# A change to a kernel

A Trainium2 kernel in raw Bass. Each change is traced through the code before it is run; then its result is given, and at the end why.

## The inputs

From the reference program:

~~~python
kernel_name = 'mk_decoder_preln_d1_seqx_r4_a85ea0'
~~~

The reference program's inputs, by name, type and shape:

~~~text
x: float32 [16, 128, 256]
ctx_1024: float32 [16, 128, 256]
L0_attn_Wq: float32 [256, 1024]
L0_attn_Wk: float32 [256, 1024]
L0_attn_Wv: float32 [256, 1024]
L0_attn_Wr: float32 [1024, 256]
L0_xattn_w_q: float32 [256, 1024]
L0_xattn_w_k: float32 [256, 1024]
L0_xattn_w_v: float32 [256, 1024]
L0_xattn_w_o: float32 [1024, 256]
L0_ffn_w_in: float32 [1024, 256]
L0_ffn_w_out: float32 [256, 512]
L0_ffn_w1: float32 [1024, 256]
L0_ffn_w2: float32 [8, 256, 512]
L0_ffn_wg: float32 [2, 256]
L0_ffn_we: float32 [8, 256]
L0_ffn_gb: float32 [2]
L0_ffn_eb: float32 [8]
~~~

## The kernel

This version passes the check below. Parts that the changes do not touch are left out, as marked.

~~~python
from contextlib import ExitStack
import concourse.bass as bass
from concourse import mybir
F32 = mybir.dt.float32
F32R = mybir.dt.float32r
BF16 = mybir.dt.bfloat16
ACT = mybir.ActivationFunctionType
ALU = mybir.AluOpType
AX = mybir.AxisListType
P = 128
B, S, D = 16, 128, 256
HEADS, HD = 16, 64
INNER = HEADS * HD
HID = 512
GROUPS, PER_GROUP = 2, 4
NE = GROUPS * PER_GROUP
NG = GROUPS + NE
# ... lines 18 to 20 left out
SCALE = HD ** -0.5
TPG = 4
GT = TPG * P
NGRP = B // TPG
# ... lines 25 to 31 stand in the diff
FIN = 2
OUTS = NE // 2 + 1
def build(nc, x, ctxT, wq, wk, wv, wr, xq, xk, xv, xr, w1, win, wout, w2, wgate, bgate, out):
    ctx = ExitStack()
    with ctx:
        def sem(name):
            return ctx.enter_context(nc.semaphore(name))
        def sb(name, shape, dt=F32, stack=ctx):
            return stack.enter_context(nc.sbuf_tensor(name, shape, dt))
        def ps(name):
            return ctx.enter_context(nc.psum_tensor(name, [P, 2, 512], F32))
        xres = sb("xres", [P, B, D])
        stage = sb("stage", [P, STAGES, CHUNK])
        ident = sb("ident", [P, P])
        identb = sb("identb", [P, P], BF16)
        maskb = sb("maskb", [P, TPG, P], BF16)
# ... lines 48 to 51 left out
        mv = sb("mv", [P, TPG, 2])
        veps = sb("veps", [P, TPG])
        rstd = sb("rstd", [P, TPG])
        mhalf = sb("mhalf", [P, TPG])
        eps = sb("eps", [P, TPG])
        psS, psW, psT, psA = ps("psS"), ps("psW"), ps("psT"), ps("psA")
        x_in = [sem(f"x_in{g}") for g in range(NGRP)]
        stage_in = [sem(f"stage_in{k}") for k in range(STAGES)]
        gate_in, ctx_in = sem("gate_in"), sem("ctx_in")
        zeroed, consts, ffn_ones, ffn_consts = sem("zeroed"), sem("consts"), sem("ffn_ones"), sem("ffn_consts")
        w_hi, w_lo = sem("w_hi"), sem("w_lo")
        g_hi, g_lo = sem("g_hi"), sem("g_lo")
        c_hi, c_lo = sem("c_hi"), sem("c_lo")
# ... lines 65 to 75 stand in the diff
            sem("gate_mm"), sem("gate_biased"), sem("gate_T"), sem("gate_copied"), sem("gate_step"), sem("gate_exp"), sem("wse_done"))
        ab_mm, silu_done, h_done, h_hi, h_lo = (
            sem("ab_mm"), sem("silu_done"), sem("h_done"), sem("h_hi"), sem("h_lo"))
        out_mm, out_used, acc_done, fin_done = sem("out_mm"), sem("out_used"), sem("acc_done"), sem("fin_done")
        stored = [sem(f"stored{i}") for i in range(FIN)]
        def flat(ap):
            return ap.rearrange("p a b -> p (a b)")
# ... lines 83 to 86 left out
        def product(o, lhs, rhs, start, stop, **kw):
            (lh, ll), (rh, rl) = lhs, rhs
            nc.tensor.matmul(o, lh, rl, start=start, stop=False, **kw)
            nc.tensor.matmul(o, lh, rh, start=False, stop=False, **kw)
            return nc.tensor.matmul(o, ll, rh, start=False, stop=stop, **kw)
        def ln_stats(dve, g, row_g):
# ... lines 93 to 95 left out
            dve.sem_inc(bn_seen, 1)
            for t in range(TPG):
                nc.vector.bn_aggr(mv[:, t, :], bnst[:, t, :]).then_inc(mv_done, 1)
        def ln_rows(dve, g, row_g):
            dve.wait_ge(rstd_done, g + 1)
            if not (isinstance(g, int) and g == 0):
                dve.wait_ge(zT_mm, g * KT)
# ... lines 103 to 114 stand in the diff
                for t in range(TPG):
                    mm = nc.tensor.transpose(banks[:, k, t * P:(t + 1) * P], z[:, t, k * P:(k + 1) * P], ident[:])
                mm.then_inc(zT_mm, 1)
        def z_split_hi(act, g, banks):
            for k in range(KT):
                act.wait_ge(zT_mm, g * KT + k + 1)
                nc.scalar.activation(zhi[:, k, :], banks[:, k, :], ACT.Copy).then_inc(z_hi, 1)
        def z_split_lo(dve, g, banks):
            for k in range(KT):
                dve.wait_ge(z_hi, g * KT + k + 1)
# ... lines 125 to 131 stand in the diff
        def piece(n, shape):
            return stage[:, n % STAGES, 0:shape[1] * shape[2]].rearrange("p (a b) -> p a b", a=shape[1])
        def load(sp, n, src):
            if n >= STAGES:
                sp.wait_ge(w_lo, n - STAGES + 1)
            sp.dma_start(piece(n, src.shape), src).then_inc(stage_in[n % STAGES], 16)
        def weights_hi(act, n, dst, scale=1.0):
            act.wait_ge(stage_in[n % STAGES], 16 * (n // STAGES + 1))
            nc.scalar.activation(dst, piece(n, dst.shape), ACT.Copy, scale=scale).then_inc(w_hi, 1)
        def weights_lo(dve, n, dst, hi, scale=1.0):
# ... lines 142 to 144 left out
        def k_rows(w):
            return w.rearrange("(k p) n -> p k n", p=P)
        w2_rows = w2.rearrange("(k p) (e n) -> k p e n", p=P, e=NE)
        att = ExitStack()
        with att:
            def ab(name, shape, dt=F32):
                return sb(name, shape, dt, att)
            wh = [ab(f"w{n}_hi", [P, KT, INNER], F32R) for n in "qkv"]
# ... lines 153 to 170 stand in the diff
            pieces = [(k_rows(w), h[:], l[:], f) for w, h, l, f in
                      ((wq, wh[Q], wl[Q], SCALE), (wk, wh[K], wl[K], 1.0), (wv, wh[V], wl[V], 1.0), (wr, wo_hi, wo_lo, 1.0))]
            N_SELF = len(pieces)
            pieces += [(k_rows(xv), wh[V][:], wl[V][:], 1.0)]
            for c, r in ((lower, slice(0, HP)), (upper, slice(HP, PAIRS))):
                pieces += [(k_rows(xq)[:, :, c], wh[Q][:, :, c], wl[Q][:, :, c], SCALE),
# ... lines 177 to 186 stand in the diff
            @block.sync
            def _(sp):
                xv_ = x.rearrange("(g t p) d -> g p t d", p=P, t=TPG)
                sp.dma_start(xres[:, 0:TPG, :], xv_[0]).then_inc(x_in[0], 16)
                for n in range(3):
                    load(sp, n, pieces[n][0])
# ... lines 193 to 210 stand in the diff
                nc.gpsimd.memset(identb[:], 0.0).then_inc(zeroed, 1)
# ... lines 212 to 270 stand in the diff
                        act.wait_ge(gate_in, 32)
                        nc.scalar.activation(gws[0][:], graw[:], ACT.Copy).then_inc(g_hi, 1)
                def first_hi(n):
                    weights_hi(act, n, pieces[n][1], pieces[n][3])
                first_hi(Q)
# ... lines 276 to 312 stand in the diff
                    for i in range(2):
                        half = flat(xres[:, bass.ds((G - sub * NGRP) * TPG + 2 * i, 2), :])
                        r = nc.vector.tensor_tensor(half, psA[:, i, :], half, ALU.add)
                    r.then_inc(res_done, 1)
# ... lines 317 to 353 stand in the diff
                    if isinstance(G, int) and (G, j) == GATE_AT:
                        dve.wait_ge(g_hi, 1)
                        nc.vector.tensor_tensor(gws[1][:], graw[:], gws[0][:].bitcast(F32),
# ... lines 357 to 362 stand in the diff
                first_lo(Q)
# ... lines 364 to 392 stand in the diff
                    if jj == 0:
                        g = G + j // PAIRS
                        pe.wait_ge(z_lo, (g + 1) * KT)
                        if sub == 1:
                            pe.wait_ge(c_lo, g + 1 - NGRP)
# ... lines 398 to 406 stand in the diff
                            mm = product(psW[:, n, :], (wh[n][:, k, c], wl[n][:, k, c]), (hi[:, k, :], lo[:, k, :]),
                                         k == 0, k == KT - 1)
                        mm.then_inc(qk_mm, 1)
                def v_project(sub, half, t, bank):
                    hi, lo = (chi, clo) if sub == 1 else (zhi, zlo)
                    c = slice(half * HALF * HD, (half + 1) * HALF * HD)
                    r = slice(t * P, (t + 1) * P)
                    for k in range(KT):
                        mm = product(psW[:, bank, :], (hi[:, k, r], lo[:, k, r]), (wh[V][:, k, c], wl[V][:, k, c]),
                                     k == 0, k == KT - 1)
                    mm.then_inc(v_mm, 1)
# ... lines 418 to 496 stand in the diff
                z_transposes(pe, 0, psW)
                pe.wait_ge(w_lo, 1)
# ... lines 499 to 526 stand in the diff
            silu = fb("silu", [P, 2, GT])
            h = fb("h", [P, 2, GT])
            logitsT = fb("logitsT", [NG, GT])
            logits = fb("logits", [P, TPG, NG])
# ... lines 531 to 542 left out
            fin = fb("fin", [P, FIN, D])
            AB = [psS[:, 0, :], psS[:, 1, :], psW[:, 0, :], psW[:, 1, :]]
            OB = [psT[:, 0, :], psT[:, 1, :], psA[:, 0, :], psA[:, 1, :]]
            L0 = 2 * NGRP
# ... lines 547 to 555 stand in the diff
                for slot in stored:
                    sp.sem_inc(slot, 16)
                for i in range(STAGES, len(late)):
                    load(sp, N0 + i, late[i][0])
                with sp.Fori(0, NGRP) as g:
                    for t in range(TPG):
                        sp.wait_ge(fin_done, g * TPG + t + 1)
                        sp.dma_start(out[bass.ds((g * TPG + t) * P, P), :], fin[:, t % FIN, :]).then_inc(stored[t % FIN], 16)
                for slot in stored:
                    sp.wait_ge(slot, 16 * (B // FIN + 1))
            @block2.gpsimd
            def _(pool):
                nc.gpsimd.memset(earlier[:], 1.0).then_inc(ffn_ones, 1)
# ... lines 569 to 575 stand in the diff
                    if not first:
                        z_split_hi(act, g + L0, psS)
                    for m in range(MT):
                        act.wait_ge(ab_mm, g * MT + m + 1)
# ... lines 580 to 596 left out
            def _(dve):
# ... lines 598 to 673 left out
                def combine(g, t):
                    n0, a0 = g * TPG * OUTS + t * OUTS, (g * TPG + t + 1) * NE
                    chains = [fin[:, t % FIN, :], acc[:, t % 2, :]]
                    for c in range(OUTS - 1):
                        dve.wait_ge(out_mm, n0 + c + 1)
                        for i in range(2):
                            e = 2 * c + i
                            src, w, dst = OB[(t * OUTS + c) % 4][:, i * D:(i + 1) * D], wse[:, t, e:e + 1], chains[i]
# ... lines 682 to 697 left out
                def outputs(g, more=True):
# ... lines 699 to 705 left out
                    combine(g, 3)
                    if more:
                        z_split_lo(dve, g + 1 + L0, psS)
# ... lines 709 to 715 stand in the diff
                    outputs(g)
                    hidden(g + 1)
                    gating(g + 1)
                outputs(NGRP - 1, more=False)
            @block2.tensor
            def _(pe):
                def hidden(g):
                    pe.wait_ge(z_lo, (g + L0 + 1) * KT)
                    for k in range(KT):
                        mm = product(AB[2][0:NG, :], (gws[0][:, k, :], gws[1][:, k, :]), (zhi[:, k, :], zlo[:, k, :]),
                                     k == 0, k == KT - 1)
# ... lines 727 to 732 stand in the diff
                            pe.wait_ge(h_done, g * MT + m - 1)
                        for half in range(2):
                            c = slice(half * HID + (m % HT) * P, half * HID + (m % HT + 1) * P)
                            for k in range(KT):
                                if m == 0 and (half, k) == (1, KT - 1):
                                    pe.wait_ge(gate_biased, g + 1)
                                mm = product(AB[2 * (m % 2) + half], (ws[0][:, k, c], ws[1][:, k, c]),
                                             (zhi[:, k, :], zlo[:, k, :]), k == 0, k == KT - 1)
                        mm.then_inc(ab_mm, 1)
                        if m == 0:
                            for t in range(TPG):
                                mm = nc.tensor.transpose(AB[3][:, t * NG:(t + 1) * NG], logitsT[:, t * P:(t + 1) * P],
                                                         ident[0:NG, 0:NG])
                            mm.then_inc(gate_T, 1)
                def outputs(g, more=True):
                    for t in range(TPG):
                        r = slice(t * P, (t + 1) * P)
                        for c in range(OUTS):
                            n = t * OUTS + c
# ... lines 752 to 758 stand in the diff
                                    pe.wait_ge(h_lo, g * MT + MT)
                            back, place = (n - 4) // OUTS, (n - 4) % OUTS
                            if place == OUTS - 1:
                                pe.wait_ge(out_used, g * TPG + back + 2)
                            else:
                                pe.wait_ge(acc_done, (g * TPG + back + 1) * NE + 2 * place + 2)
                            for k in range(HT):
# ... lines 766 to 770 left out
                                mm = product(dst, lhs, rhs, k == 0, k == HT - 1)
                            mm.then_inc(out_mm, 1)
                        if t == 2 and more:
                            pe.wait_ge(h_done, (g + 1) * MT)
                            z_transposes(pe, g + 1 + L0, psS)
# ... lines 776 to 782 stand in the diff
                    hidden(g + 1)
                outputs(NGRP - 1, more=False)
def kernel(**inputs):
# ... lines 786 to 811 left out
~~~

## The check

Each version is built for the chip and then run in the instruction-level simulator with its race detector on. The run must end, and the outputs must be finite and agree with the reference within bounds. A version can fail by a data race, a semaphore race, a deadlock, NaN or inf, wrong values, a read of memory that it has not written, or a refusal by the build. The simulator fills memory that was never written with NaN and refuses most reads of bytes that still belong to an earlier tile. The race detector takes semaphore waits and drains, with what follows from them, as order. Queue order serves between TensorE's matmuls and transposes, except in the row-tile case below; on another engine it does not order a compute instruction's write after an earlier compute instruction's read, whatever the distance. It also counts as data races, when nothing orders them, two engines on one PSUM bank and 32-partition quadrant, reads included; two matmuls from different row tiles of one tiling mode into one bank and quadrant; and two Pool instructions in which different Q7 cores both read or both write the same 16 partitions, the cores being counted from each operand's start partition. A wait on an engine's compute instruction covers its earlier compute instructions. Most reads of SBUF or PSUM bytes last written under another tensor's name are refused, padding included.

## Change 1, to the kernel above

~~~diff
--- before.py
+++ after.py
@@ -25,7 +25,6 @@
 KT = D // P
 PAIRS = HEADS // 2
 HT = HID // P
-VP = HD + 1
 HALF = HEADS // 2
 CHUNK = KT * INNER
 STAGES = 3
@@ -65,11 +64,11 @@
         bn_done, bn_seen, mv_done, eps_done, rstd_done, z_done = (
             sem("bn_done"), sem("bn_seen"), sem("mv_done"), sem("eps_done"), sem("rstd_done"), sem("z_done"))
         zT_mm, z_hi, z_lo = sem("zT_mm"), sem("z_hi"), sem("z_lo")
-        qk_mm, q_done, k_done = sem("qk_mm"), sem("q_done"), sem("k_done")
-        v_mm, v_done = sem("v_mm"), sem("v_done")
-        s_mm, max_done, exp_done = sem("s_mm"), sem("max_done"), sem("exp_done")
-        pT_mm, pT0_done, pT1_done = sem("pT_mm"), sem("pT0_done"), sem("pT1_done")
-        av_mm, recip_done, o_done = sem("av_mm"), sem("recip_done"), sem("o_done")
+        qk_mm, q_hi, q_lo, k_hi, k_lo = sem("qk_mm"), sem("q_hi"), sem("q_lo"), sem("k_hi"), sem("k_lo")
+        v_mm, v_hi, v_lo = sem("v_mm"), sem("v_hi"), sem("v_lo")
+        s_mm, max_done, exp_done, recip_done, prob_done = (
+            sem("s_mm"), sem("max_done"), sem("exp_done"), sem("recip_done"), sem("prob_done"))
+        pT_mm, pT_hi, pT_lo = sem("pT_mm"), sem("pT_hi"), sem("pT_lo")
         oT_mm, oT_hi, oT_lo = sem("oT_mm"), sem("oT_hi"), sem("oT_lo")
         proj_mm, res_done = sem("proj_mm"), sem("res_done")
         gate_mm, gate_biased, gate_T, gate_copied, gate_step, gate_exp, wse_done = (
@@ -103,12 +102,11 @@
             for t in range(TPG):
                 nc.vector.tensor_scalar(z[:, t, :], row_tile(row_g, t), mv[:, t, 0:1], rstd[:, t:t + 1],
                                         ALU.subtract, ALU.mult).then_inc(z_done, 1)
-        def ln_scale(pool, first, end):
-            with pool.Fori(first, end) as g:
-                pool.wait_ge(mv_done, (g + 1) * TPG)
-                nc.gpsimd.tensor_tensor(veps[:], mv[:, :, 1], eps[:], ALU.add).then_inc(eps_done, 1)
-                pool.wait_ge(eps_done, g + 1)
-                nc.gpsimd.tensor_tensor(rstd[:], veps[:], mhalf[:], ALU.pow).then_inc(rstd_done, 1)
+        def ln_scale(pool, g):
+            pool.wait_ge(mv_done, (g + 1) * TPG)
+            nc.gpsimd.tensor_tensor(veps[:], mv[:, :, 1], eps[:], ALU.add).then_inc(eps_done, 1)
+            pool.wait_ge(eps_done, g + 1)
+            nc.gpsimd.tensor_tensor(rstd[:], veps[:], mhalf[:], ALU.pow).then_inc(rstd_done, 1)
         def z_transposes(pe, g, banks):
             pe.wait_ge(z_done, (g + 1) * TPG)
             for k in range(KT):
@@ -125,7 +123,6 @@
                 nc.vector.tensor_tensor(zlo[:, k, :], banks[:, k, :], zhi[:, k, :].bitcast(F32),
                                         ALU.subtract).then_inc(z_lo, 1)
         w1s = [sb(f"w1_{n}", [P, KT, 2 * HID], F32R) for n in ("hi", "lo")]
-        wins = [sb(f"win_{n}", [P, KT, 2 * HID], F32R) for n in ("hi", "lo")]
         graw = sb("graw", [P, KT, NG])
         gbias = sb("gbias", [NG, 1])
         gws = [sb(f"gw_{n}", [P, KT, NG], F32R) for n in ("hi", "lo")]
@@ -153,18 +150,18 @@
             wl = [ab(f"w{n}_lo", [P, KT, INNER], F32R) for n in "qkv"]
             wo_hi = ab("wo_hi", [P, PAIRS, D], F32R)
             wo_lo = ab("wo_lo", [P, PAIRS, D], F32R)
-            craw = ab("craw", [P, KT, GT])
+            craw = stage[:, 2, CHUNK // 2:].rearrange("p (k t) -> p k t", k=KT)
             chi = ab("chi", [P, KT, GT], F32R)
             clo = ab("clo", [P, KT, GT], F32R)
-            qk = ab("qk", [P, 2, 2, GT])
-            v = ab("v", [P, TPG, HEADS, VP])
-            nmax = ab("nmax", [P, 2, TPG])
-            prob = ab("prob", [P, 2, TPG, P])
-            probT = ab("probT", [P, 2, GT])
-            rsum = ab("rsum", [P, 2, TPG])
-            o = ab("o", [P, TPG, 2 * HD])
-            othi = ab("othi", [P, GT], F32R)
-            otlo = ab("otlo", [P, GT], F32R)
+            q = [ab(f"q_{n}", [P, GT], F32R) for n in ("hi", "lo")]
+            kd = [ab(f"kd_{n}", [P, TPG, 2, P], F32R) for n in ("hi", "lo")]
+            v = [ab(f"v_{n}", [P, TPG, INNER], F32R) for n in ("hi", "lo")]
+            nmax = ab("nmax", [P, TPG * 2])
+            prob = ab("prob", [P, TPG * 2, P])
+            psum_ = ab("psum", [P, TPG * 2])
+            rsum = ab("rsum", [P, TPG * 2])
+            pT = [ab(f"pT_{n}", [P, 2, GT], F32R) for n in ("hi", "lo")]
+            oT = [ab(f"oT_{n}", [P, 2, TPG, P], F32R) for n in ("hi", "lo")]
             Q, K, V = 0, 1, 2
             HC, HP = INNER // 2, PAIRS // 2
             lower, upper = slice(0, HC), slice(HC, INNER)
@@ -177,10 +174,17 @@
                            (k_rows(xk)[:, :, c], wh[K][:, :, c], wl[K][:, :, c], 1.0),
                            (k_rows(xr)[:, r, :], wo_hi[:, r, :], wo_lo[:, r, :], 1.0)]
             N_ATT = len(pieces)
-            pieces += [(k_rows(w1), w1s[0][:], w1s[1][:], 1.0), (k_rows(win), wins[0][:], wins[1][:], 1.0)]
-            SWAPS = {(NGRP - 1, 4): (4,), (NGRP - 1, 5): (5, 6, 7), (NGRP, 0): (8, 9, 10),
-                     (2 * NGRP - 1, 2): (11,), (2 * NGRP - 1, 3): (12,)}
+            pieces += [(k_rows(w1), w1s[0][:], w1s[1][:], 1.0)]
+            late_sources = [k_rows(win)] + [w2_rows[k] for k in range(HT)] + [k_rows(wout)]
+            SWAPS = {(NGRP - 1, 4): (4,), (NGRP - 1, 5): (5, 6), (NGRP - 1, 6): (7,), (NGRP, 0): (8, 9), (NGRP, 2): (10,),
+                     (2 * NGRP - 1, 3): (11,)}
+            assert len(pieces) == 12
+            STEPS = 2 * NGRP * PAIRS
             GATE_AT = (2 * NGRP - 1, 4)
+            N_CONST = 7
+            heads_ = [slice(h * HD, (h + 1) * HD) for h in range(2)]
+            def banks(ps_):
+                return flat(ps_[:]).rearrange("p (b h q) -> p b h q", b=TPG, h=2)
             def swaps(G, j):
                 return SWAPS.get((G, j), ()) if isinstance(G, int) else ()
             block = att.enter_context(nc.Block())
@@ -193,18 +197,21 @@
                 for g in range(1, NGRP):
                     sp.dma_start(xres[:, g * TPG:(g + 1) * TPG, :], xv_[g]).then_inc(x_in[g], 16)
                 ctx_v = ctxT.rearrange("(k p) t -> p k t", p=P)
-                sp.dma_start(craw[:], ctx_v[:, :, 0:GT]).then_inc(ctx_in, 16)
                 sp.dma_start(graw[:], k_rows(wgate)).then_inc(gate_in, 16)
                 sp.dma_start(gbias[:], bgate).then_inc(gate_in, 16)
-                for n in range(3, N_ATT):
+                load(sp, 3, pieces[3][0])
+                sp.wait_ge(w_lo, 3)
+                sp.dma_start(craw, ctx_v[:, :, 0:GT]).then_inc(ctx_in, 16)
+                for n in range(4, N_ATT):
                     load(sp, n, pieces[n][0])
                 for g in range(1, NGRP):
                     sp.wait_ge(c_lo, g)
-                    sp.dma_start(craw[:], ctx_v[:, :, g * GT:(g + 1) * GT]).then_inc(ctx_in, 16)
+                    sp.dma_start(craw, ctx_v[:, :, g * GT:(g + 1) * GT]).then_inc(ctx_in, 16)
+                sp.wait_ge(c_lo, NGRP)
                 for n in range(N_ATT, len(pieces)):
                     load(sp, n, pieces[n][0])
-                for n in range(len(pieces), len(pieces) + STAGES):
-                    load(sp, n, w2_rows[n - len(pieces)])
+                for i in range(STAGES):
+                    load(sp, len(pieces) + i, late_sources[i])
             @block.gpsimd
             def _(pool):
                 nc.gpsimd.memset(ident[:], 0.0).then_inc(zeroed, 1)
@@ -212,59 +219,80 @@
                 nc.gpsimd.memset(maskb[:], 0.0).then_inc(zeroed, 1)
                 nc.gpsimd.memset(mhalf[:], -0.5).then_inc(consts, 1)
                 nc.gpsimd.memset(eps[:], EPS).then_inc(consts, 1)
-                nc.gpsimd.memset(v[:, :, :, HD:VP], 1.0).then_inc(consts, 1)
+                for t in kd:
+                    nc.gpsimd.memset(t[:].bitcast(F32), 0.0).then_inc(consts, 1)
                 pool.wait_ge(zeroed, 3)
                 for m in (ident, identb):
                     nc.gpsimd.affine_select(out=m[:], in_=m[:], compare_op=ALU.not_equal, fill=1.0, base=0,
                                             pattern=[[-1, P]], channel_multiplier=1).then_inc(consts, 1)
                 nc.gpsimd.affine_select(out=maskb[:], in_=maskb[:], compare_op=ALU.is_ge, fill=MASK, base=0,
                                         pattern=[[0, TPG], [-1, P]], channel_multiplier=1).then_inc(consts, 1)
-                pool.wait_ge(consts, 6)
-                ln_scale(pool, 0, 2 * NGRP + 1)
+                pool.wait_ge(consts, N_CONST)
+                def step(G, j, after):
+                    s = G * PAIRS + j
+                    for i in range(2):
+                        pool.wait_ge(recip_done, 2 * s + i + 1)
+                        r = slice(i * TPG, (i + 1) * TPG)
+                        nc.gpsimd.tensor_tensor(prob[:, r, :], prob[:, r, :],
+                                                rsum[:, r].unsqueeze(2).broadcast_to([P, TPG, P]),
+                                                ALU.mult).then_inc(prob_done, 1)
+                    if j == 2:
+                        ln_scale(pool, G + 1)
+                ln_scale(pool, 0)
+                with pool.Fori(0, 2 * NGRP) as G:
+                    for j in range(PAIRS):
+                        step(G, j, 0)
             @block.scalar
             def _(act):
                 act.preload_act_table(ACT.Exp)
                 def split_context(cg):
                     act.wait_ge(ctx_in, (cg + 1) * 16)
-                    nc.scalar.activation(flat(chi[:]), flat(craw[:]), ACT.Copy).then_inc(c_hi, 1)
-                def q_copy(G, j):
-                    act.wait_ge(qk_mm, G * 2 * PAIRS + 2 * j + 1)
-                    nc.scalar.activation(qk[:, j % 2, Q, :], psW[:, Q, :], ACT.Copy).then_inc(q_done, 1)
-                def v_copy(G, half, t, bank):
+                    nc.scalar.activation(flat(chi[:]), flat(craw), ACT.Copy).then_inc(c_hi, 1)
+                def qk_split(G, j):
+                    n = G * PAIRS + j
+                    act.wait_ge(qk_mm, 2 * n + 1)
+                    nc.scalar.activation(q[0][:], psW[:, Q, :], ACT.Copy).then_inc(q_hi, 1)
+                    act.wait_ge(qk_mm, 2 * n + 2)
+                    for h, r in enumerate(heads_):
+                        nc.scalar.activation(kd[0][r, :, h, :], psW[r, K, :].rearrange("p (b k) -> p b k", b=TPG),
+                                             ACT.Copy).then_inc(k_hi, 1)
+                def v_split(G, half, t, bank):
                     act.wait_ge(v_mm, G * 2 * TPG + half * TPG + t + 1)
-                    nc.scalar.activation(v[:, t, half * HALF:(half + 1) * HALF, 0:HD],
-                                         psW[:, bank, :].rearrange("p (h d) -> p h d", d=HD), ACT.Copy).then_inc(v_done, 1)
-                def oT_split(s):
+                    nc.scalar.activation(v[0][:, t, half * HC:(half + 1) * HC], psW[:, bank, :], ACT.Copy).then_inc(v_hi, 1)
+                def pT_split(s):
+                    for i in range(2):
+                        act.wait_ge(pT_mm, 2 * s + i - 1)
+                        nc.scalar.activation(pT[0][:, i, :], psT[:, i, :], ACT.Copy).then_inc(pT_hi, 1)
+                def oT_split(s, parity):
                     act.wait_ge(oT_mm, s)
-                    nc.scalar.activation(othi[:], psT[:, 0, :], ACT.Copy).then_inc(oT_hi, 1)
+                    for h, r in enumerate(heads_):
+                        nc.scalar.activation(oT[0][r, parity, :, :], banks(psT)[r, :, h, :], ACT.Copy).then_inc(oT_hi, 1)
                 def step(G, j, after, first=False):
                     s = G * PAIRS + j
                     if not first:
-                        oT_split(s)
-                    for h in range(2):
-                        act.wait_ge(max_done, 2 * s + h + 1)
+                        pT_split(s)
+                    for i in range(2):
+                        act.wait_ge(max_done, 2 * s + i + 1)
                         if not first:
-                            act.wait_ge(pT_mm, 2 * s)
-                        for b in range(TPG):
-                            e = nc.scalar.activation(prob[:, h, b, :], psS[:, h, b * P:(b + 1) * P], ACT.Exp,
-                                                     bias=nmax[:, h, b:b + 1])
+                            act.wait_ge(pT_mm, 2 * s + i - 1)
+                        for n in range(i * TPG, (i + 1) * TPG):
+                            e = nc.scalar.activation(prob[:, n, :], flat(psS[:])[:, n * P:(n + 1) * P], ACT.Exp,
+                                                     bias=nmax[:, n:n + 1], accum_out=psum_[:, n:n + 1])
                         e.then_inc(exp_done, 1)
-                    act.wait_ge(pT_mm, 2 * s + 1)
-                    nc.scalar.activation(probT[:, 0, :], psT[:, 0, :], ACT.Copy).then_inc(pT0_done, 1)
                     if j + 1 < PAIRS or after < 2:
-                        q_copy(G, j + 1)
+                        qk_split(G, j + 1)
+                    if not first:
+                        oT_split(s, (j + 1) % 2)
                     if j < TPG:
-                        v_copy(G, 1, j, 0)
+                        v_split(G, 1, j, 0)
                     if j == PAIRS - 2:
                         z_split_hi(act, G + 1, psW)
                         if after == 1:
                             split_context(G + 1 - NGRP)
                     if j == PAIRS - 1 and after < 2:
                         for t in range(TPG):
-                            v_copy(G + 1, 0, t, t % 2)
+                            v_split(G + 1, 0, t, t % 2)
                     for n in swaps(G, j):
-                        if n == N_ATT - 1:
-                            act.wait_ge(proj_mm, NGRP * PAIRS)
                         _, hi, _, scale = pieces[n]
                         weights_hi(act, n, hi, scale)
                     if isinstance(G, int) and (G, j) == GATE_AT:
@@ -276,37 +304,58 @@
                 z_split_hi(act, 0, psW)
                 first_hi(K)
                 first_hi(V)
-                q_copy(0, 0)
+                qk_split(0, 0)
                 first_hi(N_SELF - 1)
                 for t in range(TPG):
-                    v_copy(0, 0, t, t % 2)
+                    v_split(0, 0, t, t % 2)
                 step(0, 0, 0, first=True)
+                step(0, 1, 0)
                 with act.Fori(0, NGRP - 1) as G:
-                    for j in range(1, PAIRS):
+                    for j in range(2, PAIRS):
                         step(G, j, 0)
-                    step(G + 1, 0, 0)
-                for j in range(1, PAIRS):
+                    for j in range(2):
+                        step(G + 1, j, 0)
+                for j in range(2, PAIRS):
                     step(NGRP - 1, j, 1)
-                step(NGRP, 0, 1)
+                for j in range(2):
+                    step(NGRP, j, 1)
                 with act.Fori(NGRP, 2 * NGRP - 1) as G:
-                    for j in range(1, PAIRS):
+                    for j in range(2, PAIRS):
                         step(G, j, 1)
-                    step(G + 1, 0, 1)
-                for j in range(1, PAIRS):
+                    for j in range(2):
+                        step(G + 1, j, 1)
+                for j in range(2, PAIRS):
                     step(2 * NGRP - 1, j, 2)
-                oT_split(2 * NGRP * PAIRS)
+                pT_split(STEPS)
+                oT_split(STEPS, 1)
             @block.vector
             def _(dve):
-                def k_copy(G, j):
-                    dve.wait_ge(qk_mm, G * 2 * PAIRS + 2 * j + 2)
-                    nc.vector.tensor_copy(qk[:, j % 2, K, :], psW[:, K, :]).then_inc(k_done, 1)
-                def oT_split(s):
-                    dve.wait_ge(oT_hi, s)
-                    nc.vector.tensor_tensor(otlo[:], psT[:, 0, :], othi[:].bitcast(F32),
-                                            ALU.subtract).then_inc(oT_lo, 1)
+                def qk_split(G, j):
+                    n = G * PAIRS + j
+                    dve.wait_ge(q_hi, n + 1)
+                    nc.vector.tensor_tensor(q[1][:], psW[:, Q, :], q[0][:].bitcast(F32), ALU.subtract).then_inc(q_lo, 1)
+                    for h, r in enumerate(heads_):
+                        dve.wait_ge(k_hi, 2 * n + h + 1)
+                        nc.vector.tensor_tensor(kd[1][r, :, h, :], psW[r, K, :].rearrange("p (b k) -> p b k", b=TPG),
+                                                kd[0][r, :, h, :].bitcast(F32), ALU.subtract).then_inc(k_lo, 1)
+                def v_split(G, half, t, bank):
+                    dve.wait_ge(v_hi, G * 2 * TPG + half * TPG + t + 1)
+                    c = slice(half * HC, (half + 1) * HC)
+                    nc.vector.tensor_tensor(v[1][:, t, c], psW[:, bank, :], v[0][:, t, c].bitcast(F32),
+                                            ALU.subtract).then_inc(v_lo, 1)
+                def pT_split(s):
+                    for i in range(2):
+                        dve.wait_ge(pT_hi, 2 * s + i - 1)
+                        nc.vector.tensor_tensor(pT[1][:, i, :], psT[:, i, :], pT[0][:, i, :].bitcast(F32),
+                                                ALU.subtract).then_inc(pT_lo, 1)
+                def oT_split(s, parity):
+                    for h, r in enumerate(heads_):
+                        dve.wait_ge(oT_hi, 2 * s + h - 1)
+                        nc.vector.tensor_tensor(oT[1][r, parity, :, :], banks(psT)[r, :, h, :],
+                                                oT[0][r, parity, :, :].bitcast(F32), ALU.subtract).then_inc(oT_lo, 1)
                 def split_context(cg):
                     dve.wait_ge(c_hi, cg + 1)
-                    nc.vector.tensor_tensor(flat(clo[:]), flat(craw[:]), flat(chi[:]).bitcast(F32),
+                    nc.vector.tensor_tensor(flat(clo[:]), flat(craw), flat(chi[:]).bitcast(F32),
                                             ALU.subtract).then_inc(c_lo, 1)
                 def residual(G, sub):
                     dve.wait_ge(proj_mm, (G + 1) * PAIRS)
@@ -317,37 +366,37 @@
                 def step(G, j, after, first=False, sub=0):
                     s = G * PAIRS + j
                     row_g = G + 1 - after * NGRP
-                    dve.wait_ge(s_mm, s + 1)
-                    for h in range(2):
-                        nc.vector.tensor_reduce(nmax[:, h, :], psS[:, h, :].rearrange("p (b k) -> p b k", k=P),
+                    for i in range(2):
+                        dve.wait_ge(s_mm, 2 * s + i + 1)
+                        nc.vector.tensor_reduce(nmax[:, i * TPG:(i + 1) * TPG], psS[:, i, :].rearrange("p (n k) -> p n k", k=P),
                                                 AX.X, ALU.max, negate=True).then_inc(max_done, 1)
                     if not first:
-                        oT_split(s)
-                    if j == 1:
+                        pT_split(s)
+                    if j == 2:
                         if after:
-                            dve.wait_ge(res_done, G + 2 - NGRP if isinstance(G, int) else NGRP)
+                            dve.wait_ge(res_done, (G + 2 - NGRP if isinstance(G, int) else NGRP) + 1)
                         ln_stats(dve, G + 1, row_g)
-                    dve.wait_ge(pT_mm, 2 * s + 2)
-                    nc.vector.tensor_copy(probT[:, 1, :], psT[:, 1, :]).then_inc(pT1_done, 1)
+                    for i in range(2):
+                        dve.wait_ge(exp_done, 2 * s + i + 1)
+                        r = slice(i * TPG, (i + 1) * TPG)
+                        nc.vector.reciprocal(rsum[:, r], psum_[:, r]).then_inc(recip_done, 1)
                     if j + 1 < PAIRS or after < 2:
-                        k_copy(G, j + 1)
-                    if j == 3:
+                        qk_split(G, j + 1)
+                    if j == 4:
                         ln_rows(dve, G + 1, row_g)
-                    av = [psS[:, h, 0:TPG * VP].rearrange("p (b d) -> p b d", d=VP) for h in range(2)]
-                    for h in range(2):
-                        dve.wait_ge(av_mm, 2 * s + h + 1)
-                        nc.vector.reciprocal(rsum[:, h, :], av[h][:, :, HD]).then_inc(recip_done, 1)
-                    for h in range(2):
-                        dve.wait_ge(recip_done, 2 * s + h + 1)
-                        n = nc.vector.tensor_tensor(o[:, :, h * HD:(h + 1) * HD], av[h][:, :, 0:HD],
-                                                    rsum[:, h, :].unsqueeze(2).broadcast_to([P, TPG, HD]), ALU.mult)
-                    n.then_inc(o_done, 1)
-                    if j == 0 and not first:
+                    if not first:
+                        oT_split(s, (j + 1) % 2)
+                    if j == 1 and not (isinstance(G, int) and G == 0):
                         residual(G - 1, sub)
+                    if j < TPG:
+                        v_split(G, 1, j, 0)
                     if j == PAIRS - 2:
                         z_split_lo(dve, G + 1, psW)
                         if after == 1:
                             split_context(G + 1 - NGRP)
+                    if j == PAIRS - 1 and after < 2:
+                        for t in range(TPG):
+                            v_split(G + 1, 0, t, t % 2)
                     for n in swaps(G, j):
                         _, hi, lo, scale = pieces[n]
                         weights_lo(dve, n, lo, hi, scale)
@@ -357,6 +406,7 @@
                                                 ALU.subtract).then_inc(g_lo, 1)
                 def first_lo(n):
                     weights_lo(dve, n, pieces[n][2], pieces[n][1], pieces[n][3])
+                dve.sem_inc(res_done, 1)
                 dve.wait_ge(x_in[0], 16)
                 ln_stats(dve, 0, 0)
                 ln_rows(dve, 0, 0)
@@ -364,29 +414,36 @@
                 z_split_lo(dve, 0, psW)
                 first_lo(K)
                 first_lo(V)
-                k_copy(0, 0)
+                qk_split(0, 0)
                 first_lo(N_SELF - 1)
+                for t in range(TPG):
+                    v_split(0, 0, t, t % 2)
                 for g in range(1, NGRP):
                     dve.wait_ge(x_in[g], 16)
                 step(0, 0, 0, first=True)
+                step(0, 1, 0)
                 with dve.Fori(0, NGRP - 1) as G:
-                    for j in range(1, PAIRS):
+                    for j in range(2, PAIRS):
                         step(G, j, 0)
-                    step(G + 1, 0, 0)
-                for j in range(1, PAIRS):
+                    for j in range(2):
+                        step(G + 1, j, 0)
+                for j in range(2, PAIRS):
                     step(NGRP - 1, j, 1)
-                step(NGRP, 0, 1, sub=0)
+                for j in range(2):
+                    step(NGRP, j, 1)
                 with dve.Fori(NGRP, 2 * NGRP - 1) as G:
-                    for j in range(1, PAIRS):
+                    for j in range(2, PAIRS):
                         step(G, j, 1)
-                    step(G + 1, 0, 1, sub=1)
-                for j in range(1, PAIRS):
+                    for j in range(2):
+                        step(G + 1, j, 1, sub=1)
+                for j in range(2, PAIRS):
                     step(2 * NGRP - 1, j, 2)
-                oT_split(2 * NGRP * PAIRS)
+                pT_split(STEPS)
+                oT_split(STEPS, 1)
                 residual(2 * NGRP - 1, 1)
             @block.tensor
             def _(pe):
-                pe.wait_ge(consts, 6)
+                pe.wait_ge(consts, N_CONST)
                 def qk_project(sub, G, j):
                     jj = j % PAIRS
                     sources = [(zhi, zlo), (chi, clo) if sub == 1 else (zhi, zlo)]
@@ -398,9 +455,9 @@
                     if jj % HP == 0:
                         pe.wait_ge(w_lo, (7 if jj == 0 else 10) if sub == 1 else 2)
                     if j == 1:
-                        pe.wait_ge(v_done, G * 2 * TPG + TPG)
+                        pe.wait_ge(v_lo, G * 2 * TPG + TPG)
                     elif 2 <= j <= TPG + 1:
-                        pe.wait_ge(v_done, G * 2 * TPG + TPG + j - 1)
+                        pe.wait_ge(v_lo, G * 2 * TPG + TPG + j - 1)
                     for n, (hi, lo) in enumerate(sources):
                         for k in range(KT):
                             c = slice(jj * P, (jj + 1) * P)
@@ -418,79 +475,76 @@
                 def v_first_half(sub, G):
                     for t in range(TPG):
                         if t < 2:
-                            pe.wait_ge((q_done, k_done)[t], G * PAIRS + 1)
+                            pe.wait_ge((q_lo, k_lo)[t], (t + 1) * (G * PAIRS + 1))
                         else:
-                            pe.wait_ge(v_done, G * 2 * TPG + t - 1)
+                            pe.wait_ge(v_lo, G * 2 * TPG + t - 1)
                         v_project(sub, 0, t, t % 2)
-                def oT_transposes(s):
-                    pe.wait_ge(o_done, s)
+                def scores(sub, s, first=False):
+                    pe.wait_ge(q_lo, s + 1)
+                    pe.wait_ge(k_lo, 2 * s + 2)
+                    for i in range(2):
+                        if not first:
+                            pe.wait_ge(exp_done, 2 * s + i - 1)
+                        if sub == 0:
+                            nc.tensor.matmul(psS[:, i, :], identb[:], maskb[:].rearrange("p a b -> p (a b)"),
+                                             start=True, stop=False, skip_group_check=True)
+                        for b in (2 * i, 2 * i + 1):
+                            c = slice(b * P, (b + 1) * P)
+                            mm = product(psS[:, i, (b % 2) * D:(b % 2 + 1) * D], tuple(t[:, c] for t in q),
+                                         tuple(flat(t[:, b, :, :]) for t in kd),
+                                         sub == 1, True, skip_group_check=True)
+                        mm.then_inc(s_mm, 1)
+                def p_transposes(s):
+                    for i in range(2):
+                        pe.wait_ge(prob_done, 2 * s + i - 1)
+                        for n in range(TPG):
+                            mm = nc.tensor.transpose(psT[:, i, n * P:(n + 1) * P], prob[:, i * TPG + n, :], ident[:])
+                        mm.then_inc(pT_mm, 1)
+                def weighted_values(s, j):
+                    c = slice(j * P, (j + 1) * P)
+                    for i in range(2):
+                        pe.wait_ge(pT_lo, 2 * s + i - 1)
+                        for b in (2 * i, 2 * i + 1):
+                            r = slice((b % 2) * D, (b % 2 + 1) * D)
+                            mm = product(psT[:, i, r], tuple(t[:, b, c] for t in v), tuple(t[:, i, r] for t in pT),
+                                         True, True, skip_group_check=True)
+                    mm.then_inc(oT_mm, 1)
+                def out_project(j, parity):
                     for t in range(TPG):
-                        mm = nc.tensor.transpose(psT[:, 0, t * P:(t + 1) * P], o[:, t, :], ident[:])
-                    mm.then_inc(oT_mm, 1)
-                def out_project(s, j, tiles):
-                    pe.wait_ge(oT_lo, s)
-                    for t in tiles:
-                        r = slice(t * P, (t + 1) * P)
-                        mm = product(psA[:, t // 2, (t % 2) * D:(t % 2 + 1) * D], (othi[:, r], otlo[:, r]),
+                        mm = product(psA[:, t // 2, (t % 2) * D:(t % 2 + 1) * D], tuple(o[:, parity, t, :] for o in oT),
                                      (wo_hi[:, j, :], wo_lo[:, j, :]), j == 0 and t % 2 == 0, j == PAIRS - 1,
                                      skip_group_check=True)
-                    if tiles[-1] == TPG - 1:
-                        mm.then_inc(proj_mm, 1)
-                def scores(sub, s, j):
-                    pe.wait_ge(q_done, s + 1)
-                    pe.wait_ge(k_done, s + 1)
-                    if sub == 0:
-                        for h in range(2):
-                            nc.tensor.matmul(psS[:, h, :], identb[:], maskb[:].rearrange("p a b -> p (a b)"),
-                                             start=True, stop=False, skip_group_check=True)
-                    q = j % 2
-                    for b in range(TPG):
-                        c = slice(b * P, (b + 1) * P)
-                        for h in range(2):
-                            r = slice(h * HD, (h + 1) * HD)
-                            mm = nc.tensor.matmul(psS[:, h, c], qk[r, q, Q, c], qk[r, q, K, c],
-                                                  start=sub == 1, stop=True, skip_group_check=True)
-                    mm.then_inc(s_mm, 1)
-                def step(sub, G, j, after, first=False):
+                    mm.then_inc(proj_mm, 1)
+                def step(sub, G, j, after, depth=2):
                     s = G * PAIRS + j
-                    if not first:
-                        oT_transposes(s)
-                    scores(sub, s, j)
+                    scores(sub, s, first=depth == 0)
+                    if depth > 0:
+                        if depth > 1:
+                            pe.wait_ge(oT_lo, 2 * s - 2)
+                        p_transposes(s)
                     if j + 1 < PAIRS:
                         qk_project(sub, G, j + 1)
                     elif after < 2:
                         qk_project(after, G, j + 1)
-                    if not first:
-                        pe.wait_ge(oT_lo, s)
-                    for h in range(2):
-                        pe.wait_ge(exp_done, 2 * s + h + 1)
-                        for b in range(TPG):
-                            mm = nc.tensor.transpose(psT[:, h, b * P:(b + 1) * P], prob[:, h, b, :], ident[:])
-                        mm.then_inc(pT_mm, 1)
-                    if not first:
+                    if depth > 0:
                         if j == 1:
-                            if not (isinstance(G, int) and G == 0):
-                                pe.wait_ge(res_done, G)
+                            pe.wait_ge(v_lo, G * 2 * TPG + TPG)
+                        if j == HP + 1:
+                            pe.wait_ge(v_lo, G * 2 * TPG + 2 * TPG)
+                        weighted_values(s, (j - 1) % PAIRS)
+                    if depth > 1:
+                        if j == 2:
+                            pe.wait_ge(res_done, G + 1)
                             pe.wait_ge(w_lo, 8 if sub == 1 else 4)
-                        if j == HP + 1 and sub == 1:
-                            pe.wait_ge(w_lo, N_ATT)
-                        out_project(s, (j - 1) % PAIRS, range(0, 2))
-                    if j % HP == 0:
-                        pe.wait_ge(v_done, G * 2 * TPG + (TPG if j == 0 else 2 * TPG))
-                    for h, done in enumerate((pT0_done, pT1_done)):
-                        pe.wait_ge(done, s + 1)
-                        for b in range(TPG):
-                            mm = nc.tensor.matmul(psS[:, h, b * VP:(b + 1) * VP], probT[:, h, b * P:(b + 1) * P],
-                                                  v[:, b, 2 * j + h, :], start=True, stop=True)
-                        mm.then_inc(av_mm, 1)
-                    if not first:
-                        out_project(s, (j - 1) % PAIRS, range(2, TPG))
+                        if j == HP + 2 and sub == 1:
+                            pe.wait_ge(w_lo, 11)
+                        out_project((j - 2) % PAIRS, j % 2)
                     if j < TPG:
-                        pe.wait_ge(q_done, s + 2)
+                        pe.wait_ge(q_lo, s + 2)
                         v_project(sub, 1, j, 0)
                     if j == PAIRS - 2:
-                        pe.wait_ge(q_done, s + 2)
-                        pe.wait_ge(k_done, s + 2)
+                        pe.wait_ge(q_lo, s + 2)
+                        pe.wait_ge(k_lo, 2 * (s + 2))
                         z_transposes(pe, G + 1, psW)
                     if j == PAIRS - 1 and after < 2:
                         v_first_half(after, G + 1)
@@ -499,28 +553,36 @@
                 qk_project(0, 0, 0)
                 pe.wait_ge(w_lo, 3)
                 v_first_half(0, 0)
-                step(0, 0, 0, 0, first=True)
+                step(0, 0, 0, 0, depth=0)
+                step(0, 0, 1, 0, depth=1)
                 with pe.Fori(0, NGRP - 1) as G:
-                    for j in range(1, PAIRS):
+                    for j in range(2, PAIRS):
                         step(0, G, j, 0)
-                    step(0, G + 1, 0, 0)
-                for j in range(1, PAIRS):
+                    for j in range(2):
+                        step(0, G + 1, j, 0)
+                for j in range(2, PAIRS):
                     step(0, NGRP - 1, j, 1)
-                step(1, NGRP, 0, 1)
+                for j in range(2):
+                    step(1, NGRP, j, 1)
                 with pe.Fori(NGRP, 2 * NGRP - 1) as G:
-                    for j in range(1, PAIRS):
+                    for j in range(2, PAIRS):
                         step(1, G, j, 1)
-                    step(1, G + 1, 0, 1)
-                for j in range(1, PAIRS):
+                    for j in range(2):
+                        step(1, G + 1, j, 1)
+                for j in range(2, PAIRS):
                     step(1, 2 * NGRP - 1, j, 2)
-                end = 2 * NGRP * PAIRS
-                oT_transposes(end)
-                out_project(end, PAIRS - 1, range(TPG))
+                pe.wait_ge(oT_lo, 2 * STEPS - 2)
+                p_transposes(STEPS)
+                out_project(PAIRS - 2, 0)
+                weighted_values(STEPS, PAIRS - 1)
+                pe.wait_ge(oT_lo, 2 * STEPS)
+                out_project(PAIRS - 1, 1)
         ffn = ExitStack()
         with ffn:
             def fb(name, shape, dt=F32):
                 return sb(name, shape, dt, ffn)
             wouts = [fb(f"wout_{n}", [P, HT, D], F32R) for n in ("hi", "lo")]
+            wins = [fb(f"win_{n}", [P, KT, 2 * HID], F32R) for n in ("hi", "lo")]
             w2s = [fb(f"w2_{n}", [P, HT, NE * D], F32R) for n in ("hi", "lo")]
             earlier = fb("earlier", [P, NE, NE])
             hids = [fb(f"hid_{n}", [P, 2 * HT, GT], F32R) for n in ("hi", "lo")]
@@ -547,9 +609,11 @@
             MT = 2 * HT
             GSTEPS = 19
             N0 = len(pieces)
-            late = [(w2_rows[k], *(w[:, k, :].rearrange("p (e n) -> p e n", e=NE) for w in w2s)) for k in range(HT)] + \
-                   [(k_rows(wout), wouts[0][:], wouts[1][:])]
-            LATE_AT = 1
+            parts = [(wins[0][:], wins[1][:])] + \
+                    [tuple(w[:, k, :].rearrange("p (e n) -> p e n", e=NE) for w in w2s) for k in range(HT)] + \
+                    [(wouts[0][:], wouts[1][:])]
+            late = [(src, *hl) for src, hl in zip(late_sources, parts)]
+            LATE_AT = 0
             block2 = ffn.enter_context(nc.Block())
             @block2.sync
             def _(sp):
@@ -569,7 +633,8 @@
                 pool.wait_ge(ffn_ones, 1)
                 nc.gpsimd.affine_select(out=earlier[:], in_=earlier[:], compare_op=ALU.is_gt, fill=0.0, base=0,
                                         pattern=[[1, NE], [-1, NE]], channel_multiplier=0).then_inc(ffn_consts, 1)
-                ln_scale(pool, 2 * NGRP + 1, 3 * NGRP)
+                with pool.Fori(2 * NGRP + 1, 3 * NGRP) as g:
+                    ln_scale(pool, g)
             @block2.scalar
             def _(act):
                 def group(g, first=False):
@@ -709,7 +774,7 @@
                 dve.sem_inc(acc_done, NE)
                 dve.sem_inc(out_used, 1)
                 dve.wait_ge(ffn_consts, 1)
-                dve.wait_ge(res_done, L0)
+                dve.wait_ge(res_done, L0 + 1)
                 hidden(0, first=True)
                 gating(0)
                 with dve.Fori(0, NGRP - 1) as g:
@@ -727,6 +792,8 @@
                     mm.then_inc(gate_mm, 1)
                     for m in range(MT):
                         ws = w1s if m < HT else wins
+                        if m == HT:
+                            pe.wait_ge(w_lo, N0 + 1)
                         if m == 1:
                             pe.wait_ge(gate_copied, g + 1)
                         if m >= 2:
@@ -752,7 +819,7 @@
                             shared = c == OUTS - 1
                             if t == 0:
                                 if c == 0:
-                                    pe.wait_ge(w_lo, N0 + HT)
+                                    pe.wait_ge(w_lo, N0 + 1 + HT)
                                     pe.wait_ge(h_lo, g * MT + HT)
                                 if shared:
                                     pe.wait_ge(w_lo, N0 + len(late))
@@ -776,7 +843,7 @@
                 pe.wait_ge(gate_in, 32)
                 pe.wait_ge(g_lo, 1)
                 pe.wait_ge(w_lo, N0)
-                pe.wait_ge(res_done, L0)
+                pe.wait_ge(res_done, L0 + 1)
                 hidden(0)
                 with pe.Fori(0, NGRP - 1) as g:
                     outputs(g)
~~~

### Trace

1. Hunks in order.
- Constants: `VP` goes.
- Semaphores: `q_hi/q_lo/k_hi/k_lo`, `v_hi/v_lo`, `prob_done`, `pT_hi/pT_lo` replace the copy semaphores.
- `ln_scale`: becomes a single trip.
- `wins`: moves to the `ffn` stack.
- att buffers: `craw` becomes the second half of stage slot 2; `q`, `kd`, `v`, `pT`, `oT` become hi/lo pairs.
- `pieces`/`SWAPS`: 12 pieces; swap places move to (NGRP-1,6), (NGRP,2) and (2*NGRP-1,3).
- SP: load order changes.
- Pool: memsets `kd`, scales `prob` by `rsum`, does `ln_scale` at j == 2.
- ACT and DVE: new splits; explicit steps now j = 0,1, loops run j from 2.
- PE: depth-2 pipeline over psS, psT, psA; new `w_lo` waits.
- FFN: `win` joins the late pieces, `LATE_AT = 0`, `res_done` offset by one.

2. Space. Shown common buffers: `xres` 16384, `stage` 3·2048·4 = 24576, `ident`, `identb`, `maskb` 1792, `w1s` 16384, small ones a few hundred. `z`, `zhi`, `zlo` are in left-out lines; their uses suggest 4096 + 8192. That gives about 71.9 KB. The att stack: six weights 49152, `wo` 16384, `chi/clo` 8192, `q` 4096, `kd` 8192, `v` 32768, `prob` 4096, `pT` 8192, `oT` 8192, statistics 96, in all 139360. The total is about 211284 bytes against about 208 KiB, the usable size the Trainium skill gives for a partition's SBUF after the scratch. It fits if those hidden sizes hold.

3. Does `craw` collide with staged pieces? Slot 2 holds pieces 2, 5, 8 and 11. Piece 2 fills 2048 words, and `sp.wait_ge(w_lo, 3)` precedes the first `craw` load. Pieces 5 and 8 use 2·512 = 1024 words, the first half. Piece 11 is full, behind `sp.wait_ge(c_lo, NGRP)`. The halves stay apart.

4. Scores. `kd` has the other head's rows zeroed, so contracting 128 rows of `q` against (h,k) columns gives both heads. Bank i holds b = 2i, 2i+1, 256 columns each. Rewriting psS bank i at step s waits `exp_done` 2s+i-1, the exp of step s-1 for that bank. In sub 1 the second `start=True` clears bits of a group already complete. At s = 0, `first` skips the wait, rightly.

5. `q` and `kd` are single buffers: can ACT overwrite them under `scores(s)`? `qk_split` waits `qk_mm` 2n+1 for n = s+1, and that projection follows `scores(s)` on PE. The `kd` memsets come before ACT's writes through `consts` (2 + 2 + 3 = 7 = `N_CONST`), PE and `qk_mm`. Whether the builder minds zeros memset as F32 and read as F32R is not stated by the Trainium skill.

6. prob and psT. Pool multiplies after `recip_done` 2s+i+1; PE waits `prob_done` 2s+i-1 at the next step; ACT's next exp waits `pT_mm` 2s+i-1. At s = 1: 1 and 2 in each case. `weighted_values` overwrites psT bank i only after `pT_lo` 2s+i-1, and `p_transposes` only after `oT_lo` 2s-2. ACT reading rows 64–127 while DVE reads rows 0–63 uses different quadrants, which the Trainium skill gives as safe within a bank. `oT` parity j % 2 at `out_project` matches (j'+1) % 2 of the step before.

7. v. Half 1 of group G+1 is written from step 0, while pair 7 of G is read at that same step. `v_project` follows `weighted_values` on PE and ACT waits `v_mm`, so the write comes later. PE waits `v_lo` 8G+4 at j = 1 and 8G+8 at j = 5, as the halves require.

8. residual. DVE seeds `res_done` with 1; PE at j = 2 waits G+1, which the seed plus G residuals meet. Step 1's residual waits `proj_mm` 8G; pair 7 of G-1 is projected at PE's step 1. No cycle.

9. Weight swaps: does each swap place get run with an integer G? NGRP = 16/4 = 4, PAIRS = 8, HP = 4. `swaps` is `SWAPS.get((G, j), ()) if isinstance(G, int) else ()`.
- Pieces 0–3 come from `first_hi`/`first_lo`: `w_lo` = 4.
- (3,4), (3,5), (3,6) lie in `for j in range(2, PAIRS): step(NGRP - 1, j, 1)`, integers: `w_lo` = 5, 7, 8.
- (4,0) lies in `for j in range(2): step(NGRP, j, 1)`, an integer: `w_lo` = 10.
- (4,2) holds piece 10. Integer group-4 steps are only j = 0 and 1. Step j = 2 of group 4 is traced inside `with act.Fori(NGRP, 2 * NGRP - 1) as G:`, and likewise for `dve`, where G is the loop variable. `isinstance(G, int)` is there precisely because of such values. `swaps` returns () and neither engine emits piece 10.
- (7,3) holds piece 11 and is an integer step.

10. Who waits for piece 10? PE's `step` has `if j == HP + 2 and sub == 1: pe.wait_ge(w_lo, 11)`, without an integer test. The loop `with pe.Fori(NGRP, 2 * NGRP - 1) as G: ... step(1, G, j, 1)` meets it at G = 4, j = 6. `w_lo` then stands at 10.

11. Can any other increment bring it to 11? `weights_lo` is called by `first_lo` (4 pieces), by `swaps`, and for late pieces in the second block. The next is piece 11 at DVE step (7,3). That step needs `s_mm` of group 7, which PE issues only after passing group 4, j = 6. ACT and DVE finish what PE has issued, then stop on the next counts, such as `v_mm`, `s_mm` or `qk_mm`. Nothing raises `w_lo`. The old table placed such swaps at (NGRP,0), which stayed an integer step; the change of the loop split to j = 2 lost the new place.

12. Earlier waits, briefly. SP's `load` of piece 10 needs `w_lo` 8, met at (3,6). PE's `w_lo` 7 at `qk_project(1, 3, 8)`, 8 at (4,2) and 10 at the projection of pair 4 are met. Overwrites are guarded: `wo` rows 0–3 at (3,6) follow `oT_mm` of that step, hence `out_project` of pair 3 at step 5.

13. Weighing. No earlier race or bad read follows from the printed lines; the space margin and the F32R zeros are the lesser risks. The lost swap is certain on every schedule. Forecast: PE will stop for ever at `pe.wait_ge(w_lo, 11)` in the first cross-attention group, with `w_lo` at 10, and the run will deadlock.

Verdict before the run: it deadlocks (chance of passing: 3 in 100).

### Result

The version deadlocked.

~~~text
DeadlockException: Deadlock detected!
simulate(): machine quiescent with 32 timeline(s) still parked — deadlock:
  core 0 I-1077: parked on SemWait { wait: SyncWait { sync_type: semaphore, id: 125, ant_name: Some("zT_mm"), wait_mode: sem_ge_reg, wait_value: None, wait_reg: Some("Activation_tmp_1074") }, receive_overhead_ns: 8 }
  core 0 I-222: parked on SemWait { wait: SyncWait { sync_type: semaphore, id: 139, ant_name: Some("recip_done"), wait_mode: sem_ge_reg, wait_value: None, wait_reg: Some("Pool_tmp_219") }, receive_overhead_ns: 35 }
  core 0 I-2359: parked on SemWait { wait: SyncWait { sync_type: semaphore, id: 126, ant_name: Some("z_hi"), wait_mode: sem_ge_reg, wait_value: None, wait_reg: Some("DVE_tmp_2356") }, receive_overhead_ns: 7 }
  core 0 I-4604: parked on SemWait { wait: SyncWait { sync_type: semaphore, id: 114, ant_name: Some("w_lo"), wait_mode: sem_ge_imm, wait_value: Some(11), wait_reg: None }, receive_overhead_ns: 29 }
[cut]
~~~

## Trying a fix

Steps 9 to 11 found it: I-4604 is PE parked on `w_lo` at 11, which only the lost piece 10 could supply. A repair needs an integer place after pair 7's self-attention `out_project`; (NGRP, 1) qualifies, its `v_split` waiting on PE's later `v_mm`.

~~~diff
--- before.py
+++ after.py
@@ -177,5 +177,5 @@
             pieces += [(k_rows(w1), w1s[0][:], w1s[1][:], 1.0)]
             late_sources = [k_rows(win)] + [w2_rows[k] for k in range(HT)] + [k_rows(wout)]
-            SWAPS = {(NGRP - 1, 4): (4,), (NGRP - 1, 5): (5, 6), (NGRP - 1, 6): (7,), (NGRP, 0): (8, 9), (NGRP, 2): (10,),
+            SWAPS = {(NGRP - 1, 4): (4,), (NGRP - 1, 5): (5, 6), (NGRP - 1, 6): (7,), (NGRP, 0): (8, 9), (NGRP, 1): (10,),
                      (2 * NGRP - 1, 3): (11,)}
             assert len(pieces) == 12
~~~

Step (4, 1) is traced with an integer G on ACT and DVE, so `w_lo` reaches 11 before PE's wait at (4, 6), and 12 at (7, 3). The load of piece 10 needs only `w_lo` 8, met at (3, 6). The overwrite of `wo` rows 4 to 7 follows `v_split`, hence pair 7's last read. The remaining risk is a fault hidden so far in later cross-attention or in the feed-forward block, whose late-piece lines are partly left out. Chance of passing: 82 in 100.

The patched version passed the check.

The run confirms that with piece 10 at `(NGRP, 1)` the program ends and the outputs agree within bounds; the patched version was not run on a chip. The patch cures the fault: both engines now emit the split, and no wait is added or loosened. Only that swap's place is given up: it now runs one step earlier than the change meant, at j = 1 instead of j = 2. PE's literal `11` could be `N_ATT`, so that it follows `pieces`.

## Why change 1 failed

The rule comes from the code: a swap is emitted only at a step traced with an integer G, while a wait in PE's `step` has no such filter. Before the change the same filter was there, but the piece that PE awaited as N_ATT had the key `(NGRP, 0)`, an integer step.

A chip would hang too (not run): no instruction that can run before PE passes that wait supplies the eleventh increment.

The trace in hindsight. The forecast was right; steps 9 and 10 decided it.
Step 11 is false in "the change of the loop split to j = 2 lost the new place": under the old split only j = 0 was an integer step of group 4, so key 2 would have been lost there too; the key is at fault. Its stops "such as `v_mm`, `s_mm` or `qk_mm`" are `zT_mm` for ACT and `z_hi` for DVE.
Step 6 is false in "1 and 2 in each case": Pool's `recip_done` waits at s = 1 are 3 and 4.
Step 2 rested on left-out lines. The runs settle the doubts that the build would refuse the space or the F32R zeros, and the patched version passed with both unchanged.

To carry over. When a schedule table is looked up only for Python-integer indices, check each key, after a change to the keys or to the loop split, against the steps traced with an integer index, and recount every wait that expects its increments.
